# A change to a kernel

A Trainium2 kernel in Tile. Each change is traced through the code before it is run; then its result is given, and at the end why.

## The inputs

From the reference program:

~~~python
kernel_name = 'mk_recurrent_d1_jaxref_r4_863e00'
~~~

The reference program's inputs, by name, type and shape:

~~~text
L0_attn_src: float32 [4, 2048, 256]
L0_attn_Wq: float32 [256, 1024]
L0_attn_bq: float32 [1024]
L0_attn_Wk: float32 [256, 1024]
L0_attn_bk: float32 [1024]
L0_attn_Wv: float32 [256, 1024]
L0_attn_bv: float32 [1024]
L0_attn_Wo: float32 [1024, 256]
L0_attn_bo: float32 [256]
L0_attn_W1: float32 [256, 1024]
L0_attn_b1: float32 [1024]
L0_attn_W2: float32 [1024, 256]
L0_attn_b2: float32 [256]
L0_attn_g1: float32 [256]
L0_attn_be1: float32 [256]
L0_attn_g2: float32 [256]
L0_attn_be2: float32 [256]
L0_ffn_w_gate: float32 [704, 256]
L0_ffn_w_up: float32 [704, 256]
L0_ffn_w_down: float32 [256, 704]
~~~

## The kernel

This version passes the check below.

~~~python
from contextlib import ExitStack, nullcontext
import concourse.bass as bass
import concourse.tile as tile
from concourse import mybir
from concourse.masks import make_identity
from concourse._compat import with_exitstack
F32 = mybir.dt.float32
BF16 = mybir.dt.bfloat16
AF = mybir.ActivationFunctionType
ALU = mybir.AluOpType
AX = mybir.AxisListType
P = 128
LN_EPS = 1e-5
Z_EPS = 1e-6
BLK = 16
@with_exitstack
def linear_attention_gated_by_fp4_ffn(
    ctx: ExitStack,
    tc: tile.TileContext,
    src: bass.AP,
    Wq: bass.AP,
    bq: bass.AP,
    Wk: bass.AP,
    bk: bass.AP,
    Wv: bass.AP,
    bv: bass.AP,
    Wo: bass.AP,
    bo: bass.AP,
    W1: bass.AP,
    b1: bass.AP,
    W2: bass.AP,
    b2: bass.AP,
    g1: bass.AP,
    be1: bass.AP,
    g2: bass.AP,
    be2: bass.AP,
    w_gate: bass.AP,
    w_up: bass.AP,
    w_down: bass.AP,
    out: bass.AP,
):
    nc = tc.nc
    B, S, D = src.shape
    HD = Wq.shape[1]
    DH = 64
    FF = W1.shape[1]
    I = w_gate.shape[0]
    ND = D // P
    NH = HD // P
    NF = FF // P
    NI = -(-I // P)
    TAIL = I - (NI - 1) * P
    IH = I // 2
    TB = 2
    T = TB * P
    NB = S // T
    NBLK = B * NB
    HALF = 512
    NSUB = 2 * NB
    const = ctx.enter_context(tc.tile_pool(name="const", bufs=1))
    batch = ctx.enter_context(tc.tile_pool(name="batch", bufs=2))
    work = ctx.enter_context(tc.tile_pool(name="work", bufs=2))
    small = ctx.enter_context(tc.tile_pool(name="small", bufs=4))
    dram = ctx.enter_context(tc.tile_pool(name="dram", bufs=2 * NB, space=bass.MemoryType.DRAM))
    ps = ctx.enter_context(tc.tile_pool(name="ps", bufs=4, space=bass.MemoryType.PSUM))
    pacc = ctx.enter_context(tc.tile_pool(name="pacc", bufs=2, space=bass.MemoryType.PSUM))
    def mm_tile(name):
        return ps.tile([P, 512], F32, tag="mm", name=name)
    def acc_tile(name, tag="acc"):
        return pacc.tile([P, 512], F32, tag=tag, name=name)
    def rows_of(dst, n):
        b, bi = divmod(n, NB)
        return dst[b, bi * T : (bi + 1) * T, :].rearrange("(p j) d -> p j d", j=TB)
    def mm(*args, **kw):
        return tc.keep_in_program_order(nc.tensor.matmul(*args, **kw))
    def tr(*args, **kw):
        return tc.keep_in_program_order(nc.tensor.transpose(*args, **kw))
    in_order = [True]
    class Ordered:
        def __init__(self, engine):
            self.engine = engine
        def __getattr__(self, name):
            op = getattr(self.engine, name)
            def call(*args, **kw):
                ins = op(*args, **kw)
                return tc.keep_in_program_order(ins) if in_order[0] else ins
            return call
    vector, scalar = Ordered(nc.vector), Ordered(nc.scalar)
    x_k = {}
    def load_x(n):
        x_k[n] = work.tile([P, TB, D], F32, tag="x_k", name=f"x_k_{n}")
        nc.sync.dma_start(x_k[n], rows_of(src, n))
    def load_when(dep, t, v, eng=nc.sync):
        if dep is not None:
            first = t[:1, 0, :1] if len(t.shape) == 3 else t[:1, :1]
            nc.gpsimd.tensor_copy(first, dep[:1, :1])
        eng.dma_start(t, v)
    def as_rows(v):
        return v.rearrange("(o f) -> o f", o=1).to_broadcast([P, v.shape[0]])
    load_x(0)
    wk_sb = const.tile([P, ND, HD], F32, name="wk_sb")
    wk_r = Wk.rearrange("(c p) f -> p c f", p=P)
    bk1 = const.tile([P, HD], F32, name="bk1")
    def load_wk(f, eng):
        fs = slice(f * HALF, (f + 1) * HALF)
        eng.dma_start(wk_sb[:, :, fs], wk_r[:, :, fs])
        eng.dma_start(bk1[:, fs], as_rows(bk[fs]))
    load_wk(0, nc.scalar)
    load_x(1)
    load_wk(1, nc.scalar)
    ident = const.tile([P, P], F32, name="ident")
    make_identity(nc, ident)
    warm = mm_tile("warm")
    for _ in range(24):
        tr(warm[:, :P], ident, ident)
    neg_half = const.tile([P, TB], F32, name="neg_half")
    nc.gpsimd.memset(neg_half, -0.5)
    neg_one = const.tile([P, 1], F32, name="neg_one")
    nc.gpsimd.memset(neg_one, -1.0)
    ones = const.tile([P, P], F32, name="ones")
    nc.gpsimd.memset(ones, 1.0)
    wq_sb = const.tile([P, ND, HD], F32, name="wq_sb")
    w1_sb = const.tile([P, ND, FF], F32, name="w1_sb")
    w2_sb = const.tile([P, NF, D], F32, name="w2_sb")
    row_tiles = {
        name: const.tile([P, 1, D], F32, name=f"{name}_r")
        for name in ("bo", "g1", "shift", "g2", "be2")
    }
    rows = {name: t.to_broadcast([P, TB, D]) for name, t in row_tiles.items()}
    def by_chunks(w):
        return w.rearrange("(c p) f -> p c f", p=P)
    def load_row(name, v, dep):
        load_when(dep, row_tiles[name][:, 0, :], as_rows(v))
    later = {
        0: [lambda dep: load_row("bo", bo, dep)],
        2: [lambda dep: load_when(dep, wq_sb, by_chunks(Wq))],
        3: [lambda dep: load_when(dep, w1_sb, by_chunks(W1))],
        4: [
            lambda dep: load_row("g1", g1, dep),
            lambda dep: load_row("shift", be1, dep),
            lambda dep: load_row("g2", g2, dep),
            lambda dep: load_row("be2", be2, dep),
        ],
        5: [lambda dep: load_when(dep, w2_sb, by_chunks(W2))],
    }
    cols = {}
    def add_b2(dep):
        b2_r = work.tile([P, D], F32, tag="s", name="b2_r", bufs=1)
        load_when(dep, b2_r, as_rows(b2))
        shift = row_tiles["shift"][:, 0, :]
        nc.gpsimd.tensor_tensor(shift, shift, b2_r, ALU.add)
    def small_constants():
        vs = (("bq", bq), ("b1", b1), ("bv", bv), ("g1", g1), ("be1", be1))
        n = sum(v.shape[0] // P for _, v in vs)
        brow = work.tile([n, P], F32, tag="z", name="brow", bufs=1)
        r = 0
        for name, v in vs:
            k = v.shape[0] // P
            nc.sync.dma_start(brow[r : r + k, :], v.rearrange("(c p) -> c p", p=P))
            cols[name] = (r, r + k)
            r += k
        yield
        pb = mm_tile("pb")
        tr(pb[:, :n], brow, ident[:n, :n])
        bcol = const.tile([P, n], F32, name="bcol")
        vector.tensor_copy(bcol, pb[:, :n])
        for name, (lo, hi) in cols.items():
            cols[name] = bcol[:, lo:hi]
        vector.tensor_scalar(cols["bq"], cols["bq"], 1.0, None, ALU.add)
        yield
    low = 1.5 * 2.0**22
    def fp4_scale(x, am, name):
        nb = x.shape[1]
        rs = small.tile([P, I // BLK], F32, tag="rs", name=f"rs_{name}")[:, :nb]
        vector.tensor_reduce(am, x, AX.X, ALU.max, apply_absolute_value=True)
        vector.tensor_scalar(am, am, -1.0 / 6.0, -1e-12, ALU.mult, ALU.min)
        vector.reciprocal(rs, am)
        return rs
    def fp4_grid(x, rs, y, out, name, issue=None):
        fp4_rounded(fp4_scaled(x, rs, y, name, issue), y, out)
    def fp4_scaled(x, rs, y, name, issue=None):
        nb = x.shape[1]
        m = work.tile([P, I // BLK, BLK], BF16, tag="ym", name=f"m_{name}")[:, :nb, :]
        vector.scalar_tensor_tensor(
            y, x, 1.0 - 2.0**-24, rs.unsqueeze(2).to_broadcast([P, nb, BLK]), ALU.mult, ALU.mult
        )
        with tc.issue_after(issue) if issue is not None else nullcontext():
            scalar.activation(m, y, AF.Abs, scale=2.0**22)
        return m
    def fp4_rounded(m, y, out):
        vector.scalar_tensor_tensor(y, m, low, y, ALU.max, ALU.add)
        for dst, lo, hi in out:
            vector.scalar_tensor_tensor(
                dst, m[:, lo:hi, :], low, y[:, lo:hi, :], ALU.max, ALU.subtract
            )
    def blocks(x):
        return x.rearrange("p (k e) -> p k e", e=BLK)
    wgu = const.tile([P, ND, 2 * I], F32, name="wgu")
    wd = const.tile([P, NI, D], F32, name="wd")
    nc.gpsimd.memset(wd[TAIL:, NI - 1, :], 0.0)
    NCH = NI + ND
    XBLK = NI * P // BLK
    grid = const.tile([P, NCH * TB, P], BF16, name="grid")
    scale = const.tile([P, NCH * P // BLK, TB], F32, name="scale")
    nc.gpsimd.memset(scale, 0.0)
    qT = const.tile([P, NCH, T], F32, name="qT")
    grid_h = grid[:, : NI * TB, :].rearrange("p (j c) f -> p j (c f)", j=TB)
    nc.gpsimd.memset(grid_h[:, :, I:], 0.0)
    grid_x = grid[:, NI * TB :, :].rearrange("p (c j) f -> p c j f", j=TB)
    def quantize_weight(w, n, name):
        am = small.tile([P, I // BLK], F32, tag="am", name=f"am_{name}")[:, : n // BLK]
        w3 = blocks(w[:, :n])
        rs = fp4_scale(w3, am, name)
        m = fp4_scaled(w3, rs, w3, name)
        yield
        fp4_rounded(m, w3, [(w3, 0, n // BLK)])
        vector.tensor_tensor(
            w3, w3, am.unsqueeze(2).to_broadcast([P, n // BLK, BLK]), ALU.mult
        )
        yield
    def quantize_gu(ks):
        w = work.tile([P, I], F32, tag="h", name=f"wgu_{ks[0]}")
        for i, k in enumerate(ks):
            lo, hi = k * P, (k + 1) * P
            cs = slice(i * D, (i + 1) * D)
            if hi <= I:
                nc.sync.dma_start(w[:, cs], w_gate[lo:hi, :])
            elif lo >= I:
                nc.sync.dma_start(w[:, cs], w_up[lo - I : hi - I, :])
            else:
                nc.sync.dma_start(w[: I - lo, cs], w_gate[lo:I, :])
                nc.sync.dma_start(w[I - lo :, cs], w_up[: hi - I, :])
        yield from quantize_weight(w, len(ks) * D, f"wgu_{ks[0]}")
        for i, k in enumerate(ks):
            pt = mm_tile(f"pwgu_{k}")
            for c in range(ND):
                lo = i * D + c * P
                tr(pt[:, c * P : (c + 1) * P], w[:, lo : lo + P], ident)
            scalar.copy(
                wgu[:, :, k * P : (k + 1) * P], pt[:, : ND * P].rearrange("p (c k) -> p c k", c=ND)
            )
        yield
    def load_down():
        w = work.tile([P, ND, I], F32, tag="big", name="w_down")
        nc.sync.dma_start(w, w_down.rearrange("(k p) i -> p k i", p=P))
        return w
    def quantize_down(w, k):
        yield from quantize_weight(w[:, k, :], I, f"wd_{k}")
        for i0 in range(0, NI, 4):
            n = min(4, NI - i0)
            pt = mm_tile(f"pwd_{k}_{i0}")
            for i in range(n):
                cols = slice((i0 + i) * P, min((i0 + i + 1) * P, I))
                wide = cols.stop - cols.start
                tr(pt[:wide, i * P : (i + 1) * P], w[:, k, cols], ident)
            for lo, hi, rows_ in ((0, n, P),) if i0 + n < NI else ((0, n - 1, P), (n - 1, n, TAIL)):
                scalar.copy(
                    wd[:rows_, i0 + lo : i0 + hi, k * P : (k + 1) * P],
                    pt[:rows_, lo * P : hi * P].rearrange("p (i t) -> p i t", t=P),
                )
        yield
    def stats(x, name, js=range(TB)):
        j0, j1 = js[0], js[-1] + 1
        mv = small.tile([P, TB, 2], F32, tag="mv", name=f"mv_{name}")
        rstd = small.tile([P, TB], F32, tag="rstd", name=f"rstd_{name}")
        for j in js:
            st = small.tile([P, 6], F32, tag="st", name=f"st_{name}_{j}")
            vector.bn_stats(st, x[:, j, :])
            vector.bn_aggr(mv[:, j, :], st)
        vector.tensor_scalar(rstd[:, j0:j1], mv[:, j0:j1, 1], LN_EPS, None, ALU.add)
        nc.gpsimd.tensor_tensor(rstd[:, j0:j1], rstd[:, j0:j1], neg_half[:, j0:j1], ALU.pow)
        return mv, rstd
    def normalize(dst, x, mv, rstd):
        for j in range(TB):
            vector.tensor_scalar(
                dst[:, j, :], x[:, j, :], mv[:, j, 0:1], rstd[:, j : j + 1],
                ALU.subtract, ALU.mult,
            )
    def transposes(x, name):
        pt = mm_tile(f"pt_{name}").rearrange("p (c t) -> p c t", c=ND)
        for c in range(ND):
            for j in range(TB):
                tr(
                    pt[:, c, j * P : (j + 1) * P], x[:, j, c * P : (c + 1) * P], ident
                )
        return pt
    xn_d, xnT_d = {}, {}
    keys = {}
    def keys_stats(n):
        if n not in x_k:
            load_x(n)
        return stats(x_k[n], f"0_{n}")
    def keys_norm(n, mv, rstd):
        xn = work.tile([P, TB, D], F32, tag="xn_k", name=f"xn_k_0_{n}", bufs=3)
        normalize(xn, x_k.pop(n), mv, rstd)
        xn_d[n] = dram.tile([P, TB, D], F32, tag="xn_d", name=f"xn_d_{n}")
        nc.sync.dma_start(xn_d[n], xn)
        return xn
    def keys_xnT(n, xn):
        xnT = work.tile([P, ND, T], F32, tag="xnT_k", name=f"xnT_k_0_{n}", bufs=3)
        scalar.copy(xnT, transposes(xn, f"k_{n}"))
        xnT_d[n] = dram.tile([P, ND, T], F32, tag="xnT_d", name=f"xnT_d_{n}")
        nc.sync.dma_start(xnT_d[n], xnT)
        return xnT
    def keys_in(b, sub):
        f, bi = divmod(sub, NB)
        n = b * NB + bi
        if f == 0:
            keys[b, sub] = [keys_norm(n, *keys_stats(n))]
        else:
            xn = work.tile([P, TB, D], F32, tag="xn_k", name=f"xn_k_1_{n}", bufs=3)
            xnT = work.tile([P, ND, T], F32, tag="xnT_k", name=f"xnT_k_1_{n}", bufs=3)
            keys[b, sub] = [xn, xnT]
            nc.sync.dma_start(xn, xn_d[n])
            nc.sync.dma_start(xnT, xnT_d[n])
    def keys_T(b, sub):
        f, bi = divmod(sub, NB)
        if f == 0:
            keys[b, sub].append(keys_xnT(b * NB + bi, keys[b, sub][0]))
    def key_sums(b, f, tag):
        keys[b, "acc", f] = batch.tile([P, HALF], F32, tag="kacc", name=f"kacc_{b}_{f}")
        keys[b, "pxk", f] = [acc_tile(f"pxk_{b}_{f}_{d}", tag) for d in range(ND)]
    def key_product(xnT, f, j, nm):
        fs = slice(f * HALF, (f + 1) * HALF)
        pk = mm_tile(f"pk_{nm}_{j}")
        for c in range(ND):
            mm(
                pk, xnT[:, c, j * P : (j + 1) * P], wk_sb[:, c, fs],
                start=c == 0, stop=c == ND - 1,
            )
        k1 = work.tile([P, HALF], F32, tag="q1", name=f"k1_{nm}_{j}", bufs=3)
        vector.tensor_tensor(k1, pk, bk1[:, fs], ALU.add)
        e = work.tile([P, HALF], F32, tag="e", name=f"ek_{nm}_{j}", bufs=3)
        scalar.activation(e, k1, AF.Exp, bias=neg_one)
        return k1, e
    def key_elu(b, f, k1, e, nm, first):
        kacc = keys[b, "acc", f]
        kk = work.tile([P, HALF], F32, tag="kk", name=f"kk_{nm}", bufs=3)
        ins = vector.scalar_tensor_tensor(kk, e, 1.0, k1, ALU.min, ALU.max)
        if first:
            nc.gpsimd.tensor_copy(kacc, kk)
        else:
            nc.gpsimd.tensor_tensor(kacc, kacc, kk, ALU.add)
        return kk, ins.ins
    def key_xk(b, f, xn, j, kk, first, last):
        for d in range(ND):
            mm(keys[b, "pxk", f][d], xn[:, j, d * P : (d + 1) * P], kk, start=first, stop=last)
    def keys_k(b, sub):
        f, bi = divmod(sub, NB)
        xn, xnT = keys[b, sub]
        if bi == 0:
            key_sums(b, f, "pxk")
        kks = []
        for j in range(TB):
            nm = f"{b}_{sub}"
            kk, ins = key_elu(
                b, f, *key_product(xnT, f, j, nm), f"{nm}_{j}", bi == 0 and j == 0
            )
            kks.append(kk)
        keys[b, sub].append(kks)
        return ins
    def keys_xk(b, sub):
        f, bi = divmod(sub, NB)
        xn, _, kks = keys.pop((b, sub))
        for j in range(TB):
            key_xk(b, f, xn, j, kks[j], bi == 0 and j == 0, bi == NB - 1 and j == TB - 1)
    kh, m_sb = {}, {}
    def m_of_half(b, f, dep=None, ahead=False):
        nm = f"{b}_{f}"
        fs = slice(f * HALF, (f + 1) * HALF)
        wv = batch.tile([P, ND, HALF], F32, tag="wv", name=f"wv_{nm}", bufs=1)
        load_when(dep, wv, by_chunks(Wv)[:, :, fs])
        wo = batch.tile([P, 4, D], F32, tag="wo", name=f"wo_{nm}", bufs=1)
        load_when(dep, wo, by_chunks(Wo)[:, 4 * f : 4 * f + 4, :])
        if ahead:
            yield
        if f == 0:
            kh[b] = batch.tile([P, NH, 32], F32, tag="kh", name=f"kh_{b}")
            nc.gpsimd.memset(kh[b], 0.0)
        m = m_sb[b, f] = batch.tile([P, 4, D], F32, tag="m", name=f"m_{nm}", bufs=3)
        kacc = keys.pop((b, "acc", f))
        pxk = keys.pop((b, "pxk", f))
        xk = batch.tile([P, ND, HALF], F32, tag="xk", name=f"xk_{nm}", bufs=1)
        for d in range(ND):
            scalar.copy(xk[:, d, :], pxk[d])
        pks = mm_tile(f"pks_{nm}")
        mm(pks[:1, :], ones[:, 0:1], kacc, start=True, stop=True)
        krow = work.tile([P, HALF], F32, tag="x1T", name=f"krow_{nm}", bufs=1)[:1, :]
        scalar.copy(krow, pks[:1, :])
        k_d = dram.tile([1, HALF], F32, tag="k_d", name=f"k_d_{nm}", bufs=2)
        nc.sync.dma_start(k_d, krow)
        yield
        ksum = work.tile([P, 4, P], F32, tag="ksum", name=f"ksum_{nm}", bufs=1)
        nc.sync.dma_start(
            ksum, k_d.rearrange("o (c f) -> o c f", c=4).to_broadcast([P, 4, P])
        )
        own = work.tile([P, 4, P], F32, tag="kv", name=f"own_{nm}", bufs=1)
        kcol = small.tile([P, 4], F32, tag="kcol", name=f"kcol_{nm}")
        vector.tensor_tensor(own, ksum, ident.unsqueeze(1).to_broadcast([P, 4, P]), ALU.mult)
        vector.tensor_reduce(kcol, own, AX.X, ALU.add)
        for i in range(2):
            hs = slice(i * DH, (i + 1) * DH)
            r0 = 2 * f + i
            vector.tensor_copy(kh[b][hs, 4 * f : 4 * f + 4, r0], kcol[hs, :])
        yield
        pkv = mm_tile(f"pkv_{nm}")[:, : 4 * DH].rearrange("p (c f) -> p c f", c=4)
        kv = work.tile([P, 4, P], F32, tag="kv", name=f"kv_{nm}", bufs=1)
        nc.gpsimd.memset(kv, 0.0)
        for ci in range(4):
            for d in range(ND):
                for h in range(2):
                    cs = slice(ci * P + h * DH, ci * P + (h + 1) * DH)
                    mm(
                        pkv[h * DH : (h + 1) * DH, ci, :], wv[:, d, cs], xk[:, d, cs],
                        start=d == 0, stop=d == ND - 1,
                    )
        for ci in range(4):
            for h in range(2):
                hs = slice(h * DH, (h + 1) * DH)
                c = 4 * f + ci
                vector.scalar_tensor_tensor(
                    kv[hs, ci, hs], ksum[hs, ci, hs], cols["bv"][hs, c : c + 1],
                    pkv[hs, ci, :], ALU.mult, ALU.add,
                )
        yield
        for c2 in range(2):
            pm = mm_tile(f"pm_{nm}_{c2}").rearrange("p (c d) -> p c d", c=2)
            for ci in range(2):
                mm(
                    pm[:, ci, :], kv[:, 2 * c2 + ci, :], wo[:, 2 * c2 + ci, :],
                    start=True, stop=True,
                )
            scalar.copy(m[:, 2 * c2 : 2 * c2 + 2, :], pm)
        yield
    blk = {n: {} for n in range(NBLK)}
    def load_xn(n):
        blk[n]["xn"] = work.tile([P, TB, D], F32, tag="xn", name=f"xn_{n}", bufs=2)
        nc.sync.dma_start(blk[n]["xn"], xn_d[n])
    def load_xnT(n):
        blk[n]["xnT"] = work.tile([P, ND, T], F32, tag="xnT", name=f"xnT_{n}", bufs=1)
        nc.sync.dma_start(blk[n]["xnT"], xnT_d[n])
    def scales_x(n):
        x3 = blocks(blk[n]["xn"].rearrange("p j d -> p (j d)"))
        blk[n]["rs_x"] = fp4_scale(x3, scale[:, XBLK:, :].rearrange("p k j -> p j k"), f"x_{n}")
    def grid_of_x(n, issue=None):
        xn = blk[n]["xn"]
        y = work.tile([P, TB * D // BLK, BLK], F32, tag="y", name=f"y_{n}", bufs=1)
        per_j = D // BLK
        out = [
            (
                grid_x[:, :, j, :].rearrange("p c (k e) -> p c k e", e=BLK),
                j * per_j, (j + 1) * per_j,
            )
            for j in range(TB)
        ]
        fp4_grid(
            blocks(xn.rearrange("p j d -> p (j d)")), blk[n].pop("rs_x"), y, out, f"x_{n}", issue
        )
        nc.gpsimd.tensor_tensor(xn, xn, rows["bo"], ALU.add)
    def scales_h(n, j):
        blk[n]["rs_h", j] = fp4_scale(blocks(blk[n]["h"][j]), scale[:, : I // BLK, j], f"h_{n}_{j}")
    def grid_of_h(n, j, issue=None):
        h3 = blocks(blk[n]["h"][j])
        fp4_grid(
            h3, blk[n].pop(("rs_h", j)), h3, [(blocks(grid_h[:, j, :I]), 0, I // BLK)],
            f"h_{n}_{j}", issue,
        )
    gridT = {}
    def chunks_of(h, x):
        return slice(0 if h else NI, NCH if x else NI)
    def spread_scales(n, h, x):
        cs = chunks_of(h, x)
        wide = cs.stop - cs.start
        ptT = mm_tile(f"pscale_{n}")[:, :P]
        tr(ptT, scale.rearrange("p k j -> p (k j)"), ident)
        sT = work.tile([P, P], F32, tag="scaleT", name=f"scaleT_{n}", bufs=1)
        scalar.copy(sT, ptT)
        s_d = dram.tile([P, P], F32, tag="scale_d", name=f"scale_d_{n}", bufs=2)
        nc.sync.dma_start(s_d, sT)
        by_block = s_d.rearrange("(c k j) t -> k c (j t)", c=NCH, j=TB)
        for k in range(P // BLK):
            nc.sync.dma_start(
                qT[k * BLK : (k + 1) * BLK, cs, :],
                by_block[k : k + 1, cs, :].to_broadcast([BLK, wide, T]),
            )
    def grid_T(n, lo, hi):
        if n not in gridT:
            gridT[n] = work.tile([P, NCH * TB, P], BF16, tag="gridT", name=f"gridT_{n}", bufs=1)
        nc.sync.dma_start(
            gridT[n][:, lo:hi, :], grid[:, lo:hi, :].rearrange("p m f -> p (m f)"), transpose=True
        )
    def quantized_x(n):
        qx = qT[:, NI:, :]
        t = gridT[n][:, NI * TB :, :].rearrange("p (c j) t -> p c (j t)", j=TB)
        return vector.tensor_tensor(qx, qx, t, ALU.mult)
    def quantized_h(n, j):
        qh = qT[:, :NI, j * P : (j + 1) * P]
        return vector.tensor_tensor(qh, qh, gridT[n][:, j * NI : (j + 1) * NI, :], ALU.mult)
    def gate_up(n):
        blk[n]["h"] = []
        for j in range(TB):
            h = work.tile([P, I], F32, tag="h", name=f"h_{n}_{j}")
            blk[n]["h"].append(h)
            for i in range(2):
                halves = []
                for part in range(2):
                    pg = mm_tile(f"pg_{n}_{j}_{i}_{part}")[:, :IH]
                    lo = part * I + i * IH
                    for c in range(ND):
                        mm(
                            pg, qT[:, NI + c, j * P : (j + 1) * P], wgu[:, c, lo : lo + IH],
                            start=c == 0, stop=c == ND - 1,
                        )
                    halves.append(pg)
                    if part == 0:
                        yield
                hh = h[:, i * IH : (i + 1) * IH]
                scalar.activation(hh, halves[0], AF.Silu)
                ins = vector.tensor_tensor(hh, hh, halves[1], ALU.mult)
                if (j, i) == (1, 0):
                    blk[n]["late"] = ins.ins
                yield
    def down(n, j):
        if j == 0:
            blk[n]["pd"] = acc_tile(f"pd_{n}").rearrange("p (j d) -> p j d", j=TB)
        pd = blk[n]["pd"]
        for i in range(NI):
            mm(
                pd[:, j, :], qT[:, i, j * P : (j + 1) * P], wd[:, i, :], start=i == 0, stop=i == NI - 1
            )
        if j < TB - 1:
            return
        g = work.tile([P, TB, D], F32, tag="g", name=f"g_{n}")
        scalar.activation(g, pd, AF.Silu)
        o = work.tile([P, TB, D], F32, tag="o", name=f"o_{n}")
        x = work.tile([P, TB, D], F32, tag="x", name=f"x_{n}", bufs=1)
        nc.sync.dma_start(x, rows_of(src, n))
        nc.gpsimd.tensor_tensor(o, g, rows["be2"], ALU.mult)
        nc.gpsimd.tensor_tensor(o, o, x, ALU.add)
        nc.gpsimd.tensor_tensor(g, g, rows["g2"], ALU.mult)
        blk[n]["g"], blk[n]["o"] = g, o
    def q_of(n, first=None):
        xnT = blk[n].pop("xnT")
        zq = work.tile([P, NH, T], F32, tag="big", name=f"zq_{n}")
        blk[n]["zq"] = zq
        behind = None
        for cc in range(0, NH, 2):
            pq = mm_tile(f"pq_{n}_{cc}").rearrange("p (c t) -> p c t", c=2)
            q1 = work.tile([P, 2, T], F32, tag="q1", name=f"q1_{n}_{cc}", bufs=3)
            e = work.tile([P, 2, T], F32, tag="e", name=f"e_{n}_{cc}", bufs=3)
            for ci in range(2):
                c = cc + ci
                for d in range(ND):
                    mm(
                        pq[:, ci, :], wq_sb[:, d, c * P : (c + 1) * P], xnT[:, d, :],
                        start=d == 0, stop=d == ND - 1,
                    )
            for ci in range(2):
                c = cc + ci
                scalar.activation(
                    q1[:, ci, :], pq[:, ci, :], AF.Identity, bias=cols["bq"][:, c : c + 1]
                )
            scalar.activation(e, q1, AF.Exp, bias=neg_one)
            if first is not None and cc == 0:
                behind = first()
            with tc.issue_after(behind.ins) if behind is not None else nullcontext():
                vector.scalar_tensor_tensor(zq[:, cc : cc + 2, :], e, 1.0, q1, ALU.min, ALU.max)
    def sums(n, issue=None):
        zq = blk[n]["zq"]
        khb = kh[n // NB]
        pz = mm_tile(f"pz_{n}")[:, :T]
        for c in range(NH):
            qs = slice(32 * (c % 4), 32 * (c % 4) + 32)
            mm(pz[qs], khb[:, c, :], zq[:, c, :], start=c < 4, stop=c >= 4)
        z = work.tile([P, T], F32, tag="z", name=f"z_{n}", bufs=1)
        with tc.issue_after(issue) if issue is not None else nullcontext():
            vector.tensor_scalar(z, pz, Z_EPS, None, ALU.add)
        ins = vector.reciprocal(z, z)
        z_d = dram.tile([P, T], F32, tag="z_d", name=f"z_d_{n}", bufs=2)
        nc.sync.dma_start(z_d, z)
        zb = blk[n]["zb"] = work.tile([P, NH, T], F32, tag="zb", name=f"zb_{n}", bufs=1)
        by_row = z_d.rearrange("(q r) t -> r q t", q=4)
        for g in range(2):
            for i in range(2):
                nc.sync.dma_start(
                    zb[i * DH : (i + 1) * DH, 4 * g : 4 * g + 4, :],
                    by_row[2 * g + i : 2 * g + i + 1].to_broadcast([DH, 4, T]),
                )
        return ins
    def qz(n):
        zq, zb = blk[n]["zq"], blk[n].pop("zb")
        for g in range(2):
            cs = slice(4 * g, 4 * g + 4)
            vector.tensor_tensor(zq[:, cs, :], zq[:, cs, :], zb[:, cs, :], ALU.mult)
    def attention(n):
        zq = blk[n].pop("zq")
        m = [m_sb[n // NB, f] for f in range(2)]
        pa = acc_tile(f"pa_{n}").rearrange("p (j d) -> p j d", j=TB)
        for j in range(TB):
            for c in range(NH):
                mm(
                    pa[:, j, :], zq[:, c, j * P : (j + 1) * P], m[c // 4][:, c % 4, :],
                    start=c == 0, stop=c == NH - 1,
                )
        x1 = work.tile([P, TB, D], F32, tag="x1", name=f"x1_{n}")
        vector.tensor_tensor(x1, blk[n].pop("xn"), pa, ALU.add)
        mv, rstd = stats(x1, f"1_{n}")
        normalize(x1, x1, mv, rstd)
        blk[n]["x1"] = x1
    def x1_T(n):
        x1 = blk[n]["x1"]
        pt = transposes(x1, f"x1_{n}")
        x1T = work.tile([P, ND, T], F32, tag="x1T", name=f"x1T_{n}", bufs=1)
        for c in range(ND):
            ins = scalar.activation(
                x1T[:, c, :], pt[:, c, :], AF.Identity,
                bias=cols["be1"][:, c : c + 1], scale=cols["g1"][:, c : c + 1],
            )
        blk[n]["x1T"] = x1T
        blk[n]["act"] = ins.ins
        nc.gpsimd.tensor_tensor(x1, x1, rows["g1"], ALU.mult)
        nc.gpsimd.tensor_tensor(x1, x1, rows["shift"], ALU.add)
    def ffn_1(n, chunks=range(NF)):
        x1T = blk[n]["x1T"]
        if "hT" not in blk[n]:
            blk[n]["hT"] = work.tile([P, NF, T], F32, tag="big", name=f"hT_{n}")
        hT = blk[n]["hT"]
        for cc in chunks[::2]:
            pf = mm_tile(f"pf_{n}_{cc}").rearrange("p (c t) -> p c t", c=2)
            for ci in range(2):
                c = cc + ci
                for d in range(ND):
                    mm(
                        pf[:, ci, :], w1_sb[:, d, c * P : (c + 1) * P], x1T[:, d, :],
                        start=d == 0, stop=d == ND - 1,
                    )
            for ci in range(2):
                c = cc + ci
                scalar.activation(
                    hT[:, c, :], pf[:, ci, :], AF.Gelu, bias=cols["b1"][:, c : c + 1]
                )
    def ffn_2(n, j, chunks=range(NF)):
        if "py" not in blk[n]:
            blk[n]["py"] = acc_tile(f"py_{n}").rearrange("p (j d) -> p j d", j=TB)
        py, hT = blk[n]["py"], blk[n]["hT"]
        for c in chunks:
            mm(
                py[:, j, :], hT[:, c, j * P : (j + 1) * P], w2_sb[:, c, :],
                start=c == 0, stop=c == NF - 1,
            )
    def output(n, js=range(TB)):
        j0, j1 = js[0], js[-1] + 1
        g, o, x1, py = (blk[n][k] for k in ("g", "o", "x1", "py"))
        s = work.tile([P, TB, D], F32, tag="s", name=f"s_{n}_{j0}", bufs=1)
        vector.tensor_tensor(s[:, j0:j1, :], x1[:, j0:j1, :], py[:, j0:j1, :], ALU.add)
        mv, rstd = stats(s, f"2_{n}_{j0}", js)
        for j in js:
            vector.scalar_tensor_tensor(
                s[:, j, :], s[:, j, :], mv[:, j, 0:1], g[:, j, :], ALU.subtract, ALU.mult
            )
        for j in js:
            vector.scalar_tensor_tensor(
                o[:, j, :], s[:, j, :], rstd[:, j : j + 1], o[:, j, :], ALU.mult, ALU.add
            )
        nc.sync.dma_start(rows_of(out, n)[:, j0:j1, :], o[:, j0:j1, :])
    def step(gen, times=1):
        for _ in range(times):
            next(gen, None)
    gate = gate_up(0)
    constants = small_constants()
    xn = keys_norm(0, *keys_stats(0))
    for f in range(2):
        fs = slice(f * HALF, (f + 1) * HALF)
        nc.gpsimd.tensor_scalar(bk1[:, fs], bk1[:, fs], 1.0, None, ALU.add)
        key_sums(0, f, ("pxk", "acc")[f])
    xnT = keys_xnT(0, xn)
    ready = weight = iter(())
    for n in range(NB):
        more = n + 1 < NB
        tiles = [(f, j) for f in range(2) for j in range(TB)]
        k, kk = {}, {}
        def product(i):
            k[i] = key_product(xnT, *tiles[i], f"0_{n}_{tiles[i][0]}")
        def elu(i):
            f, j = tiles[i]
            kk[i], _ = key_elu(0, f, *k[i], f"0_{n}_{f}_{j}", n == 0 and j == 0)
        def onto_xn(i):
            f, j = tiles[i]
            key_xk(0, f, xn, j, kk[i], n == 0 and j == 0, not more and j == TB - 1)
        product(0)
        if more:
            st = keys_stats(n + 1)
        product(1)
        elu(0)
        product(2)
        dep = kk[0]
        elu(1)
        if more:
            xn_next = keys_norm(n + 1, *st)
        elu(2)
        onto_xn(0)
        product(3)
        if 2 * n < 2 * I // P:
            weight = quantize_gu(range(2 * n, min(2 * n + 2, 2 * I // P)))
        step(weight)
        for load in later.get(n, ()):
            load(dep)
        onto_xn(1)
        step(ready)
        if n < 2:
            step(constants)
        onto_xn(2)
        elu(3)
        if not more:
            quantized_x(-1)
        if more:
            xnT = keys_xnT(n + 1, xn_next)
        step(weight)
        onto_xn(3)
        ready = weight
        if n == 5:
            add_b2(dep)
            w_down_sb = load_down()
        if n == 6:
            load_xn(0)
            scales_x(0)
            spread_scales(-1, False, True)
            grid_of_x(0)
            grid_T(-1, NI * TB, NCH * TB)
            m_0 = m_of_half(0, 0, dep, ahead=True)
            step(m_0)
        if more:
            xn = xn_next
    load_xn(1)
    load_xnT(0)
    down_0, down_1 = (quantize_down(w_down_sb, k) for k in range(ND))
    step(down_0)
    step(gate, 2)
    step(m_0)
    step(down_0)
    step(gate, 2)
    step(m_0)
    step(down_0)
    scales_x(1)
    step(gate)
    step(m_0)
    step(gate)
    scales_h(0, 0)
    m_half = m_of_half(0, 1)
    step(m_half)
    step(gate, 9)
    step(m_0)
    scales_h(0, 1)
    in_order[0] = False
    step(down_1)
    for sub in range(2):
        keys_in(1, sub)
    spread_scales(0, True, True)
    step(down_1)
    for j in range(TB):
        grid_of_h(0, j)
    grid_of_x(1)
    grid_T(0, 0, NCH * TB)
    last = NBLK - 1
    for n in range(NBLK):
        b, bi = divmod(n, NB)
        subs = (2 * bi, 2 * bi + 1) if b + 1 < B else ()
        if n < last:
            gate = gate_up(n + 1)
        for sub in subs:
            keys_T(b + 1, sub)
        if subs:
            step(m_half)
            q_of(n)
            step(down_1)
            load_xnT(n + 1)
            kk_ins = keys_k(b + 1, subs[0])
            with tc.issue_after(kk_ins):
                ins = quantized_x(n)
            with tc.issue_after(sums(n, ins.ins).ins):
                for j in range(TB):
                    quantized_h(n, j)
            step(m_half)
            keys_xk(b + 1, subs[0])
            step(gate, 9)
            step(m_half)
            down(n, 0)
            down(n, 1)
        elif n < last:
            def values():
                quantized_h(n, 0)
                return quantized_x(n)
            step(m_half)
            q_of(n, values)
            quantized_h(n, 1)
            load_xnT(n + 1)
            down(n, 0)
            sums(n)
            step(m_half)
            step(gate, 9)
            step(m_half)
            down(n, 1)
        else:
            for j in range(TB):
                quantized_h(n, j)
                down(n, j)
        with tc.issue_after(blk[n + 1]["late"]) if n < last else nullcontext():
            qz(n)
        if subs:
            keys_k(b + 1, subs[1])
        elif n > 0:
            ffn_2(n - 1, 0, range(NF // 2))
        attention(n)
        if n + 2 < NBLK:
            load_xn(n + 2)
        if subs:
            keys_xk(b + 1, subs[1])
            if subs[1] % NB == NB - 1:
                m_half = m_of_half(b + 1, subs[1] // NB)
                step(m_half)
        bn, bin_ = divmod(n + 1, NB)
        next_subs = (2 * bin_, 2 * bin_ + 1) if bn + 1 < B else ()
        for sub in next_subs if n > 0 else ():
            keys_in(bn + 1, sub)
        if n > 0:
            ffn_2(n - 1, 0, range(0 if subs else NF // 2, NF))
            ffn_2(n - 1, 1, range(NF // 2))
        more = n + 1 < NBLK, n + 2 < NBLK
        if more[0]:
            for j in range(TB):
                scales_h(n + 1, j)
            if more[1]:
                scales_x(n + 2)
        for sub in next_subs if n == 0 else ():
            keys_in(bn + 1, sub)
        x1_T(n)
        half_way = NF // 2 if subs else 3 * NF // 4
        if n > 0:
            ffn_2(n - 1, 1, range(NF // 2, half_way))
        if more[0]:
            spread_scales(n + 1, *more)
        if n > 0:
            ffn_2(n - 1, 1, range(half_way, NF))
        if more[0]:
            grid_of_h(n + 1, 0)
            grid_T(n + 1, 0, NI)
            grid_of_h(n + 1, 1, blk[n]["act"])
            if more[1]:
                grid_of_x(n + 2, blk[n]["act"])
            grid_T(n + 1, NI, (NCH if more[1] else NI) * TB)
        if n > 0:
            output(n - 1)
        if n + 1 == last:
            q_of(last)
            ffn_1(n, range(NF // 2))
            sums(last)
            ffn_1(n, range(NF // 2, NF))
        else:
            ffn_1(n)
    for j in range(TB):
        ffn_2(last, j)
        output(last, [j])
_INS = [
    "L0_attn_src",
    "L0_attn_Wq", "L0_attn_bq", "L0_attn_Wk", "L0_attn_bk", "L0_attn_Wv", "L0_attn_bv",
    "L0_attn_Wo", "L0_attn_bo", "L0_attn_W1", "L0_attn_b1", "L0_attn_W2", "L0_attn_b2",
    "L0_attn_g1", "L0_attn_be1", "L0_attn_g2", "L0_attn_be2",
    "L0_ffn_w_gate", "L0_ffn_w_up", "L0_ffn_w_down",
]
_OUTS = [((4, 2048, 256), "float32")]
def kernel(**inputs):
    import numpy as _np
    import concourse.bacc as _bacc
    import concourse.tile as _tile
    from concourse import mybir as _mybir
    from concourse.bass_utils import run_bass_kernel_spmd as _run
    nc = _bacc.Bacc("TRN2", target_bir_lowering=False, num_devices=1)
    arrays, args = {}, []
    for name in _INS:
        a = _np.ascontiguousarray(inputs[name])
        arrays[f"in_{name}_dram"] = a
        args.append(nc.dram_tensor(f"in_{name}_dram", a.shape, _mybir.dt.from_np(a.dtype), kind="ExternalInput").ap())
    for i, (shape, dtype) in enumerate(_OUTS):
        dt = _mybir.dt.from_np(_np.dtype(dtype))
        args.append(nc.dram_tensor(f"out_{i}_dram", shape, dt, kind="ExternalOutput").ap())
    with _tile.TileContext(nc) as tc:
        linear_attention_gated_by_fp4_ffn(tc, *args)
    r = _run(nc, [arrays], core_ids=[0])
    got = tuple(r.results[0][f"out_{i}_dram"] for i in range(len(_OUTS)))
    return got[0]
~~~

## The check

Each version is built for the chip and then run in the instruction-level simulator with its race detector on. The run must end, and the outputs must be finite and agree with the reference within bounds. A version can fail by a data race, a semaphore race, a deadlock, NaN or inf, wrong values, a read of memory that it has not written, or a refusal by the build. The simulator fills memory that was never written with NaN and refuses most reads of bytes that still belong to an earlier tile. Tile gives a tile its slot at its first write; tiles of one tag take their slots in the order in which the code first writes them, while other ready work may be reordered; a deadlock over slots is found when the kernel is built.

## Change 1, to the kernel above

~~~diff
--- before.py
+++ after.py
@@ -6,6 +6,7 @@
 from concourse._compat import with_exitstack
 F32 = mybir.dt.float32
 BF16 = mybir.dt.bfloat16
+U16 = mybir.dt.uint16
 AF = mybir.ActivationFunctionType
 ALU = mybir.AluOpType
 AX = mybir.AxisListType
@@ -296,9 +297,25 @@
         xn_d[n] = dram.tile([P, TB, D], F32, tag="xn_d", name=f"xn_d_{n}")
         nc.sync.dma_start(xn_d[n], xn)
         return xn
-    def keys_xnT(n, xn):
+    def keys_xnT(n, xn, by_dma=False):
         xnT = work.tile([P, ND, T], F32, tag="xnT_k", name=f"xnT_k_0_{n}", bufs=3)
-        scalar.copy(xnT, transposes(xn, f"k_{n}"))
+        if by_dma:
+            half = xn.bitcast(U16).rearrange("p j (c f h) -> p j h c f", c=ND, h=2)
+            apart = work.tile([P, 2, ND, TB, P], U16, tag="e", name=f"apart_{n}", bufs=3)
+            for j in range(TB):
+                for h in range(2):
+                    scalar.copy(apart[:, h, :, j, :], half[:, j, h])
+            apartT = work.tile([P, 2, ND * T], U16, tag="q1", name=f"apartT_{n}", bufs=3)
+            nc.sync.dma_start(
+                apartT.rearrange("p h (m t) -> p (h m) t", t=P),
+                apart.rearrange("p h c j f -> p (h c j f)"),
+                transpose=True,
+            )
+            scalar.copy(
+                xnT.bitcast(U16).rearrange("p c (t h) -> p h (c t)", h=2), apartT
+            )
+        else:
+            scalar.copy(xnT, transposes(xn, f"k_{n}"))
         xnT_d[n] = dram.tile([P, ND, T], F32, tag="xnT_d", name=f"xnT_d_{n}")
         nc.sync.dma_start(xnT_d[n], xnT)
         return xnT
@@ -306,17 +323,14 @@
         f, bi = divmod(sub, NB)
         n = b * NB + bi
         if f == 0:
-            keys[b, sub] = [keys_norm(n, *keys_stats(n))]
+            xn = keys_norm(n, *keys_stats(n))
+            keys[b, sub] = [xn, keys_xnT(n, xn, True)]
         else:
             xn = work.tile([P, TB, D], F32, tag="xn_k", name=f"xn_k_1_{n}", bufs=3)
             xnT = work.tile([P, ND, T], F32, tag="xnT_k", name=f"xnT_k_1_{n}", bufs=3)
             keys[b, sub] = [xn, xnT]
             nc.sync.dma_start(xn, xn_d[n])
             nc.sync.dma_start(xnT, xnT_d[n])
-    def keys_T(b, sub):
-        f, bi = divmod(sub, NB)
-        if f == 0:
-            keys[b, sub].append(keys_xnT(b * NB + bi, keys[b, sub][0]))
     def key_sums(b, f, tag):
         keys[b, "acc", f] = batch.tile([P, HALF], F32, tag="kacc", name=f"kacc_{b}_{f}")
         keys[b, "pxk", f] = [acc_tile(f"pxk_{b}_{f}_{d}", tag) for d in range(ND)]
@@ -767,8 +781,6 @@
         subs = (2 * bi, 2 * bi + 1) if b + 1 < B else ()
         if n < last:
             gate = gate_up(n + 1)
-        for sub in subs:
-            keys_T(b + 1, sub)
         if subs:
             step(m_half)
             q_of(n)
~~~

### Trace

1. The diff by hunk.
- Header: `U16 = mybir.dt.uint16` is added.
- `keys_xnT`: new flag `by_dma`. That branch adds `apart` (tag "e", bufs 3), `apartT` (tag "q1", bufs 3), four ScalarE copies, one transposing DMA on `nc.sync` and one ScalarE copy into `xnT`. The old PE path stays for the false case.
- `keys_in`: for f == 0 it now builds xnT at once by DMA. `keys_T` is deleted.
- Main loop: the `keys_T(b + 1, sub)` loop is deleted.

2. Sizes. The output shape gives B=4, S=2048, D=256, so ND=2, T=256, NB=8, NBLK=32. `apart` is 2·2·2·128 = 1024 uint16 = 2048 bytes per partition. Tag "e" otherwise holds [P,512] F32 or [P,2,T] F32, also 2048 bytes. `apartT` is 2·512 uint16 = 2048 bytes, equal to the "q1" tiles. The three bufs agree, so no pool grows.

3. Is the split into halves correct? `xn.bitcast(U16)` turns [P,2,256] F32 into [P,2,512]. In `"p j (c f h) -> p j h c f"`, c=2 and h=2 leave f=128, so element (c,f,h) sits at c·256 + f·2 + h. That is half h of float c·128+f. `half[:, j, h]` is [P,2,128] and the target `apart[:, h, :, j, :]` is [P,2,128] with steps 256 and 1. The four (j,h) copies cover all of h, c, j, f, so every byte of `apart` is written before the DMA reads it.

4. Are raw bits preserved by ScalarE? The skill page on ScalarE gives FP32 internal compute. A uint16 input is an integer 0 to 65535, below 2^24, so conversion to fp32 and back is exact. The number is an integer value rather than a float bit pattern, so no half can become a NaN. The Trainium skill does not say anything special for uint16 on ScalarE; the PSUM page allows reads of any dtype, and these operands are in SBUF at 2-byte aligned addresses. A narrow write is a hazard in PSUM, and none is written here.

5. Is the transposing DMA legal? The DMA page requires HWDGE, an SBUF destination, a 2-byte dtype, partitions a multiple of 16, 32-byte alignment and no compute. Sync issues it, the source is [128,1024], both tiles start at slot bases, and both dtypes are uint16. The page names bf16 and fp16 as examples of the 2-byte type; uint16 has the same width and the X-bar only moves bytes. A refusal on the dtype name would rest on an unseen check.

6. Does the block order agree? Source column block m' is h·4 + c·2 + j from `(h c j f)`. The destination `"p h (m t) -> p (h m) t"` with t=128 has m = 4, so block h·4 + m. Thus m = c·2 + j, and `apartT[f, h, c·256 + j·128 + p]` receives half h of xn[p, j, c·128+f]. This is the form `grid_T` relies on: out [P, m, P] against in [P, (m f)]. First block: h=0,c=0,j=0 to 0. Middle: h=0,c=1,j=1 to 3. Last: h=1,c=1,j=1 to 7.

7. Final merge. `xnT.bitcast(U16)` is [P,2,512]; in `"p c (t h) -> p h (c t)"` c steps 512 and t steps 2 over 256 positions, 256·2 = 512, so c and t merge into one dim. The output is [P,2,512], the same shape as `apartT`. Token t = j·128+p, channel c, half h land at c·512 + 2t + h, exactly the layout that `key_product` slices with `xnT[:, c, j * P : (j + 1) * P]`. Half 0 is the low word in both directions. All of xnT is written, so neither the DRAM store nor the matmul meets an unwritten word.

8. Names. `keys[b, sub]` is now `[xn, xnT]` for both values of f. `keys_k` unpacks two and appends `kks`; `keys_xk` unpacks three. The old f == 0 case reached two elements only through `keys_T`; its sole caller is deleted. The first phase calls `keys_xnT(0, xn)` and `keys_xnT(n + 1, xn_next)` without the flag, so PE transposes remain there.

9. Can tags "xnT_k" or "xn_k" deadlock, now that xnT is first written an iteration earlier? Take n=1: keys_k for subs 2 and 3 read their xnT, and both `keys_xk` calls come before `keys_in(1, 4)` and `keys_in(1, 5)`. Two new tiles of each tag are alive against three bufs. Before the loop, `keys_in(1,0)` and `(1,1)` follow the whole of batch 0. At n=0 the `keys_in` call comes later still. For f=1 (for batch 1, n=3 to 6) both tiles were already allocated here. The counts close.

10. Tags "e" and "q1". In code order, `keys_k` of the second sub frees its e and k1 through `key_elu` before `keys_in`. `apart` is freed by the DMA, `apartT` by the merge copy, both before the next `keys_in` finishes writing. The next `q_of` then takes slots. Each release stands earlier in code order than the write that needs the fourth slot, so code order itself is a feasible schedule. PE order, kept by `mm` and `tr`, follows the same code order; removing the `transposes` only removes "mm" tiles.

11. DRAM tiles: `xnT_d` has 16 bufs. At n=7, blocks 16 and 17 are written, sixteen after blocks 0 and 1; `load_xnT(0)` stands before the loop and `load_xnT(1)` in iteration 0. At n=15, blocks 24 and 25 are written, sixteen after 8 and 9, loaded in iterations 7 and 8. At n=18, blocks 30 and 31 are written, sixteen after 14 and 15, loaded by n=14. No reader of an old tile comes after the earlier new write.

12. Transposes in flight. The DMA page warns of silent corruption when two descriptor streams transpose at once. `grid_T` and the new DMA are both issued from `nc.sync`, a single stream. The DMA still has to complete before the merge copy; the framework generates that semaphore from the tile access, as it does for `gridT` and `quantized_h`.

13. Engine neighbours. The `xn` read by the apart copies is written by `normalize` on VectorE, a tracked dependency, as is the store to `xn_d`. With `in_order[0] = False`, scalar copies may move, but only within data dependencies. No `issue_after` names a new or deleted instruction.

14. Weighing. The riskiest new access is the uint16 transpose read back through the interleaved bitcast. The block index h·4 + c·2 + j on both sides closes it for layout, and the exactness of integers below 2^24 closes it for values. Slots close by counts. What remains is a builder objection to uint16 or bitcast that no printed line shows. The forecast is a pass.

Verdict before the run: it passes the check (chance of passing: 85 in 100).

### Result

The version passed the check.

## Why change 1 passed

A near version produced NaN or inf:

~~~text
NonfiniteError: apart_8_1098 has 225 nan elements, 0.171661376953125%
~~~

From that version to this one:

~~~diff
--- before.py
+++ after.py
@@ -308,6 +308,6 @@
             apartT = work.tile([P, 2, ND * T], U16, tag="q1", name=f"apartT_{n}", bufs=3)
             nc.sync.dma_start(
-                apartT.bitcast(BF16).rearrange("p h (m t) -> p (h m) t", t=P),
-                apart.bitcast(BF16).rearrange("p h c j f -> p (h c j f)"),
+                apartT.rearrange("p h (m t) -> p (h m) t", t=P),
+                apart.rearrange("p h c j f -> p (h c j f)"),
                 transpose=True,
             )
~~~

The weakest point is the intermediate data. `apart` holds the two 16-bit halves of fp32 words, and half h=0 is raw low mantissa bits with no meaning as a float. Both DMA operands are kept as `U16`, so any bit pattern is a finite integer.

The near version wrote `apart.bitcast(BF16)` and `apartT.bitcast(BF16)` in the DMA. A low half with bits 7 to 14 all set and a nonzero fraction then reads as NaN. The message reports 225 elements and 0.171661376953125%, which gives 131072 = 128·1024, all of `apart_8`. The high half of a finite fp32 keeps its finite exponent, so the NaNs must lie in the 65536 low halves. The message names the DMA's source, which fits a finiteness check on the float view rather than a wrong move of bytes.

The ScalarE copies are safe for the same reason: 0 to 65535 is exact in the FP32 compute that the ScalarE skill page gives. Block order agrees, h·4 + c·2 + j on both sides, and the last copy interleaves the halves back into `xnT`. The deciding rule, no NaN in the float-typed source of a transposing DMA, comes from the message. The DMA page lists bf16 and fp16 for the transpose, while the simulator accepted uint16; a chip run is not run.

The trace in hindsight. The forecast was right. Steps 4 and 5 decided it: integer halves below 2^24 stay exact and cannot be NaN, and both dtypes of the DMA are uint16; steps 6 and 7 close the layout. Step 5 is false in "names bf16 and fp16 as examples": the page says "2-byte (bf16, fp16) only (on the ucode-transpose path)". Its acceptance of uint16 therefore rested on a guess. The pass settles that doubt for the build and simulator only. The counts in steps 2, 9 and 11 recompute as stated, and the build's success settles the slot doubt of step 10.

To carry over. When fp32 words are split into 16-bit halves and moved, check the dtype of every view that reads them: a low half viewed as bf16 can be NaN in this check, while uint16 stays finite and is exact through an FP32 copy.
